# A change to a kernel

A Trainium2 kernel in raw Bass. Each change is traced through the code before it is run; then its result is given, and at the end why.

## The inputs

The reference program's inputs, by name, type and shape:

~~~text
x: float32 [32, 128, 128]
ctx_1024: float32 [32, 128, 128]
L0_attn_Wq: float32 [128, 1024]
L0_attn_Wk: float32 [128, 1024]
L0_attn_Wv: float32 [128, 1024]
L0_attn_Wo: float32 [1024, 128]
L0_attn_betas: float32 [1, 16, 1, 64]
L0_xattn_Wq: float32 [128, 128]
L0_xattn_Wk: float32 [128, 128]
L0_xattn_Wv: float32 [128, 128]
L0_ffn_Wg: float32 [128, 8]
L0_ffn_bg: float32 [8]
L0_ffn_W1: float32 [8, 128, 512]
L0_ffn_b1: float32 [8, 512]
L0_ffn_W2: float32 [8, 512, 128]
L0_ffn_b2: float32 [8, 128]
~~~

## The kernel

This version passes the check below. Parts that the changes do not touch are left out, as marked.

~~~python
from contextlib import ExitStack
import numpy as np
import concourse.bass as bass
from concourse import mybir
F32 = mybir.dt.float32
U32 = mybir.dt.uint32
ALU = mybir.AluOpType
ACT = mybir.ActivationFunctionType
X = mybir.AxisListType.X
P = 128
B = 32
D = 128
H = 16
SEG = 2
L = 64
DK = 64
C = 16
J = L // H
HF = C * DK
# ... lines 20 to 28 left out
def shape_constants():
    ident = np.eye(P, dtype=np.float32)
    tok = np.arange(P)
    head, seg = (tok % L) // J, tok // L
    same = head[:, None] == head[None, :]
    both = same.astype(np.float32)
    first = (same & (seg[:, None] == 0)).astype(np.float32)
    half = D // 2
    scale_vec = (np.arange(0, D, 2, dtype=np.float32) + np.float32(0.4 * D)) / np.float32(1.4 * D)
# ... lines 38 to 48 left out
    def row(values):
        return np.tile(np.asarray(values, np.float32).reshape(1, -1), (P, 1))
    iota = row(np.arange(E))
    below = (tok[:, None] < tok[None, :]).astype(np.float32)
    ones = np.ones((P, P), np.float32)
    upto = row(np.arange(E)[None, :] <= np.arange(E)[:, None])
    tile_at = row(np.arange(NT))
    full = row(P * np.arange(B))
    cols = [ident, both, first] + tabs + [decay, iota, below, ones, upto, tile_at, full]
    return np.ascontiguousarray(np.concatenate(cols, axis=1).astype(np.float32))
CONST_AT = {}
_at = 0
for _n, _w in (("ident", P), ("both", P), ("first", P), ("qcos", P), ("qsin", P), ("kcos", P), ("ksin", P),
               ("decay", P), ("iota", E), ("below", P), ("ones", P), ("upto", E * E),
               ("tile_at", NT), ("full", B)):
    CONST_AT[_n] = (_at, _at + _w)
    _at += _w
NCONST = _at
def run_steps(eng, step, n, peeled=1):
    for i in range(peeled):
        step(i, 0, True, i > 0)
        step(i, 1, True, True)
    with eng.Fori(peeled, n // 2) as i:
        step(i, 0, True, True)
        step(i, 1, True, True)
    if n % 2:
        step(n // 2, 0, True, True)
    step(n // 2, n % 2, False, True)
def is_step(t, *values):
    return isinstance(t, int) and t in values
def norm_act(act, n, ready, sq_ready):
    act.wait_ge(ready, 3)
    act.activation(n["dev"][:, :], n["var"][:, :], ACT.Sqrt).then_inc(sq_ready, 1)
def norm_dve(dve, stats, n, ready, sq_ready):
    mean, var, rstd, tmp = (n[k][:, :] for k in ("mean", "var", "rstd", "tmp"))
    def col(c):
        return stats[:, :, c:c + 1].rearrange("p b o -> p (b o)")
    dve.tensor_tensor(mean, col(1), col(4), ALU.add)
    dve.tensor_tensor(tmp, col(1), col(4), ALU.subtract)
    dve.tensor_tensor(var, col(2), col(5), ALU.add).then_inc(ready, 1)
    dve.wait_ge(ready, 1)
    dve.tensor_scalar(mean, mean, 0.5, None, ALU.mult)
    dve.tensor_scalar(var, var, 1.0 / D, EPS, ALU.mult, ALU.add)
    dve.scalar_tensor_tensor(rstd, tmp, 0.25, tmp, ALU.mult, ALU.mult).then_inc(ready, 1)
    dve.wait_ge(ready, 2)
    dve.tensor_tensor(var, var, rstd, ALU.add).then_inc(ready, 1)
    dve.wait_ge(sq_ready, 1)
    dve.reciprocal(rstd, n["dev"][:, :]).then_inc(ready, 1)
    dve.wait_ge(ready, 4)
    dve.tensor_tensor(tmp, rstd, rstd, ALU.mult).then_inc(ready, 1)
    dve.wait_ge(ready, 5)
    dve.tensor_tensor(tmp, tmp, var, ALU.mult).then_inc(ready, 1)
    dve.wait_ge(ready, 6)
    dve.tensor_scalar(tmp, tmp, -0.5, 1.5, ALU.mult, ALU.add).then_inc(ready, 1)
    dve.wait_ge(ready, 7)
    dve.tensor_tensor(rstd, rstd, tmp, ALU.mult).then_inc(ready, 1)
    dve.wait_ge(ready, 8)
def attention_phase(nc, consts, const, r_all, stats, x, Wq, Wk, Wv, Wo, betas, scratch_qv, scratch_v):
    with ExitStack() as ctx:
        def sb(name, shape):
            return ctx.enter_context(nc.sbuf_tensor(name, shape, F32))
        def sem(name):
            return ctx.enter_context(nc.semaphore(name))
# ... lines 112 to 118 stand in the diff
        ungate = sb("ungate", [P, DK])
        qk_tok = sb("qk_tok", [P, C, 2 * DK])
        e_qk = sb("e_qk", [P, C, 2 * DK])
        v_tok = sb("v_tok", [P, C, DK])
        qv_out = sb("qv_out", [P, C, 3 * DK])
        v_un = sb("v_un", [P, C, DK])
        k_sum = sb("k_sum", [P, DK])
        z = sb("z", [P, 2, DK])
        zg = sb("zg", [P, 2, DK])
        qT = sb("qT", [DK, P, C])
        kT = sb("kT", [DK, P, C])
        s_max = sb("s_max", [P, H])
        s_exp = sb("s_exp", [P, H, L])
        row_sum = sb("row_sum", [P, H])
        row_rec = sb("row_rec", [P, H])
        sq_sum = sb("sq_sum", [P, H])
        sq_rec = sb("sq_rec", [P, H])
        ps = sb("ps", [P, H, 2 * DK])
# ... lines 137 to 150 stand in the diff
        zc_ready, z_rec, z_ready = sem("zc_ready"), sem("z_rec"), sem("z_ready")
        vboth_ready, vfirst_ready, vun_ready = sem("vboth_ready"), sem("vfirst_ready"), sem("vun_ready")
        stored_qv, stored_v = sem("stored_qv"), sem("stored_v")
        qv_loaded = [sem(f"qv_loaded{i}") for i in range(2)]
        v_loaded = [sem(f"v_loaded{i}") for i in range(2)]
        turned, qT_evac, kT_evac = sem("turned"), sem("qT_evac"), sem("kT_evac")
        scored, maxed, shifted, exped = sem("scored"), sem("maxed"), sem("shifted"), sem("exped")
        row_summed, row_inv, p_ready = sem("row_summed"), sem("row_inv"), sem("p_ready")
        sq_summed, sq_inv, sqn_ready = sem("sq_summed"), sem("sq_inv"), sem("sqn_ready")
        ps_turned, psT_evac = sem("ps_turned"), sem("psT_evac")
        mem_ready, mem_evac = sem("mem_ready"), sem("mem_evac")
        att_ready, att_evac = sem("att_ready"), sem("att_evac")
        out_ready, res_ready = sem("out_ready"), sem("res_ready")
        NLOAD = 6
        block = ctx.enter_context(nc.Block())
        @block.sync
        def _(sp):
            sp.dma_start(r_all[:, :, :], x.rearrange("b p d -> p b d")).then_inc(loaded, 16)
            sp.dma_start(const[:, :], consts).then_inc(loaded, 16)
# ... lines 170 to 176 stand in the diff
                    return
                t = 2 * half + p
                sp.wait_ge(sq_ready, t + 1)
                sp.wait_ge(vboth_ready, t + 1)
                sp.wait_ge(vfirst_ready, t + 1)
                for n, w in ((0, 3 * DK), (1, 2 * DK)):
                    sp.dma_start(scratch_qv[bass.ds(t, 1), n * L:(n + 1) * L, :, 0:w].rearrange("o p c e -> (o p) c e"),
                                 qv_out[n * L:(n + 1) * L, :, 0:w]).then_inc(stored_qv, 16)
                sp.wait_ge(vun_ready, t + 1)
                sp.dma_start(scratch_v[bass.ds(t, 1)].rearrange("o p c e -> (o p) c e"), v_un[:, :, :]).then_inc(stored_v, 16)
                sp.wait_ge(stored_qv, 32 * (t + 1))
                for n, w in ((0, 3 * DK), (1, 2 * DK)):
                    src = scratch_qv[bass.ds(t, 1), n * L:(n + 1) * L, :, 0:w]
                    sp.dma_start(pos_qv[p][n * L:(n + 1) * L, :, 0:w],
                                 src.rearrange("o (h j) c e -> (o j c) h e", j=J)).then_inc(qv_loaded[p], 16)
# ... lines 192 to 198 stand in the diff
            for n in range(SEG):
                for j in range(J):
                    a = n * L + j
                    pool.dma_start(gate[a:a + L - J + 1:J, :], betas.rearrange("o h q v -> (o h q) v")).then_inc(beta_loaded, 16)
            def stage_x(t, p):
                if not (isinstance(t, int) and t < 2):
                    pool.wait_ge(v_proj, 2 * (t - 1))
                pool.tensor_copy(x_cur[p][:, :], xT[:, bass.ds(t, 1), :].rearrange("p o c -> p (o c)")).then_inc(x_staged, 1)
            pool.memset(xT[:, B:B + 1, :], 0.0).then_inc(x_pad, 1)
            pool.wait_ge(x_pad, 1)
            pool.wait_ge(xt_evac, B // 4)
            stage_x(0, 0)
            def step(half, p, one, two):
                t = 2 * half + p
                if one:
                    stage_x(t + 1, 1 - p)
                if two:
                    q = 1 - p
                    u = t - 1
                    pool.wait_ge(sq_inv, t)
                    if not (isinstance(u, int) and u == 0):
                        pool.wait_ge(ps_turned, 4 * u)
                    pool.tensor_tensor(ps[:, :, DK:], pos_qv[q][:, :, 0:DK],
                                       sq_rec[:, :].unsqueeze(2).to_broadcast([P, H, DK]), ALU.mult).then_inc(sqn_ready, 1)
                if one:
                    pool.wait_ge(v_evac, 2 * (t + 1))
                    pool.wait_ge(gate_ready, 2)
                    if not (isinstance(t, int) and t == 0):
                        pool.wait_ge(stored_v, 16 * t)
                        pool.wait_ge(stored_qv, 32 * t)
                    pool.tensor_tensor(v_un[:, :, :], v_tok[:, :, :],
                                       ungate[:, :].unsqueeze(1).to_broadcast([P, C, DK]), ALU.mult).then_inc(vun_ready, 1)
                    pool.wait_ge(z_ready, t + 1)
                    pool.tensor_tensor(qv_out[0:L, :, 2 * DK:], v_tok[0:L, :, :],
                                       zg[0:L, 1, :].unsqueeze(1).to_broadcast([L, C, DK]), ALU.mult).then_inc(vfirst_ready, 1)
                    for hh in range(2):
                        pool.wait_ge(row_inv, 2 * t + hh + 1)
                        if hh == 0 and not (isinstance(t, int) and t == 0):
                            pool.wait_ge(ps_turned, 4 * t)
                        s = slice(8 * hh, 8 * hh + 8)
                        pool.tensor_tensor(ps[:, s, 0:DK], s_exp[:, s, :],
                                           row_rec[:, s].unsqueeze(2).to_broadcast([P, 8, L]), ALU.mult).then_inc(p_ready, 1)
# ... lines 241 to 246 stand in the diff
                    last = pe.transpose(banks[g][:, i * P:(i + 1) * P], r_all[:, 4 * g + i, :], cst("ident"))
                last.then_inc(xt_ready, 1)
            def step(half, p, one, two):
                t = 2 * half + p
                u = t - 1
                first = isinstance(t, int) and t == 0
                second = isinstance(t, int) and t == 1
                if one:
                    xt_b = x_cur[p][:, :]
                    pe.wait_ge(x_staged, t + 1)
                    def project(w, hh, done):
# ... lines 258 to 264 stand in the diff
                    project(w_k, 1, k_proj)
# ... lines 266 to 296 stand in the diff
                            if not second:
                                pe.wait_ge(att_evac, 4 * (u - 1) + 3 + f)
# ... lines 299 to 342 stand in the diff
                                pe.matmul(score_bank[hh][:, 0:L], qT[:, tok:tok + 2 * J, :], kT[:, tok:tok + J, :],
                                          start=True, stop=True)
                            for n in range(1 if i == 0 else 0, SEG):
                                tok = n * L + J * (8 * hh + i)
                                last = pe.matmul(score_bank[hh][n * L:(n + 1) * L, i * L:(i + 1) * L],
                                                 qT[:, tok:tok + J, :], kT[:, tok:tok + J, :], start=True, stop=True)
                        last.then_inc(scored, 1)
                if two:
                    pe.wait_ge(att_evac, 4 * u + 4)
                    if one:
# ... lines 353 to 360 stand in the diff
        def _(act):
            act.wait_ge(beta_loaded, 16 * SEG * J)
            act.activation(gate[:, :], gate[:, :], ACT.Tanh, scale=0.5).then_inc(tanh_ready, 1)
            for g in range(B // 4):
                act.wait_ge(xt_ready, g + 1)
                act.activation(xT[:, 4 * g:4 * g + 4, :], banks[g][:, :].rearrange("p (b c) -> p b c", b=4), ACT.Copy).then_inc(xt_evac, 1)
            def step(half, p, one, two):
                t = 2 * half + p
                u = t - 1
                first = isinstance(t, int) and t == 0
                second = isinstance(t, int) and t == 1
                if one:
                    for slot, proj, evac in ((1, k_proj, k_evac), (0, q_proj, q_evac)):
                        s = slice(slot * DK, (slot + 1) * DK)
                        for hh in range(2):
                            act.wait_ge(proj, 2 * t + hh + 1)
                            if hh == 0 and slot == 1 and not first:
                                act.wait_ge(turned, 4 * t)
                                act.wait_ge(sq_ready, t)
                                act.wait_ge(k_summed, t)
                            c = slice(8 * hh, 8 * hh + 8)
# ... lines 382 to 394 stand in the diff
                        if hh == 0 and not first:
                            act.wait_ge(vboth_ready, t)
                            act.wait_ge(vfirst_ready, t)
                            act.wait_ge(vun_ready, t)
# ... lines 399 to 425 stand in the diff
                        s = slice(8 * hh, 8 * hh + 8)
                        act.activation(s_exp[:, s, :], s_exp[:, s, :], ACT.Exp, scale=float(SM_SCALE)).then_inc(exped, 1)
# ... lines 428 to 433 stand in the diff
            dve.tensor_scalar(gate[:, :], gate[:, :], 0.5, 0.5, ALU.mult, ALU.add).then_inc(gate_ready, 1)
            def step(half, p, one, two):
                t = 2 * half + p
                u = t - 1
                first = isinstance(t, int) and t == 0
                if one:
                    dve.wait_ge(k_evac, 2 * t + 2)
                    dve.tensor_scalar(e_qk[:, :, DK:], e_qk[:, :, DK:], 1.0, None, ALU.min).then_inc(exp_cut, 1)
                    dve.wait_ge(exp_cut, 2 * t + 1)
                    dve.scalar_tensor_tensor(e_qk[:, :, DK:], qk_tok[:, :, DK:], 1.0, e_qk[:, :, DK:],
                                             ALU.add, ALU.max).then_inc(sk_ready, 1)
                    dve.wait_ge(sk_ready, t + 1)
                    if not first:
                        dve.wait_ge(zc_ready, t)
                    dve.tensor_reduce(k_sum[:, :], e_qk[:, :, DK:].rearrange("p c k -> p k c"), X, ALU.add).then_inc(k_summed, 1)
                    dve.wait_ge(q_evac, 2 * t + 2)
                    dve.tensor_scalar(e_qk[:, :, 0:DK], e_qk[:, :, 0:DK], 1.0, None, ALU.min).then_inc(exp_cut, 1)
                    dve.wait_ge(exp_cut, 2 * t + 2)
                    if not first:
                        dve.wait_ge(stored_qv, 32 * t)
                    dve.scalar_tensor_tensor(qv_out[:, :, 0:DK], qk_tok[:, :, 0:DK], 1.0, e_qk[:, :, 0:DK],
                                             ALU.add, ALU.max).then_inc(sq_ready, 1)
# ... lines 456 to 462 stand in the diff
                        dve.wait_ge(vboth_ready, t)
                    dve.tensor_tensor(zg[:, :, :], z[:, :, :], gate[:, :].unsqueeze(1).to_broadcast([P, 2, DK]),
                                      ALU.mult).then_inc(z_ready, 1)
                    dve.wait_ge(z_ready, t + 1)
                    dve.wait_ge(v_evac, 2 * t + 2)
                    dve.tensor_tensor(qv_out[:, :, DK:2 * DK], v_tok[:, :, :],
                                      zg[:, 0, :].unsqueeze(1).to_broadcast([P, C, DK]), ALU.mult).then_inc(vboth_ready, 1)
                    for f in range(4):
                        dve.wait_ge(turned, 4 * t + f + 1)
                        if f == 0 and not first:
                            dve.wait_ge(scored, 2 * t)
                        dve.tensor_copy(kT[:, :, 4 * f:4 * f + 4],
                                        turn_bank[f % 2][DK:, :].rearrange("p (c s) -> p s c", c=4)).then_inc(kT_evac, 1)
                    for hh in range(2):
                        s = slice(8 * hh, 8 * hh + 8)
                        bank = score_bank[hh][:, :].rearrange("p (h t) -> p h t", h=8)
                        dve.wait_ge(scored, 2 * t + hh + 1)
                        dve.tensor_reduce(s_max[:, s], bank, X, ALU.max).then_inc(maxed, 1)
                        dve.wait_ge(maxed, 2 * t + hh + 1)
                        if not first:
                            dve.wait_ge(p_ready, 2 * t - 1 + hh)
                        dve.tensor_tensor(s_exp[:, s, :], bank, s_max[:, s].unsqueeze(2).to_broadcast([P, 8, L]),
                                          ALU.subtract).then_inc(shifted, 1)
                    for hh in range(2):
                        s = slice(8 * hh, 8 * hh + 8)
                        dve.wait_ge(exped, 2 * t + hh + 1)
                        dve.tensor_reduce(row_sum[:, s], s_exp[:, s, :], X, ALU.add).then_inc(row_summed, 1)
                        dve.wait_ge(row_summed, 2 * t + hh + 1)
                        dve.reciprocal(row_rec[:, s], row_sum[:, s]).then_inc(row_inv, 1)
                if two:
                    dve.wait_ge(out_ready, t)
                    rb = r_all[:, bass.ds(u, 1), :].rearrange("p o d -> p (o d)")
                    dve.tensor_tensor(rb, proj_bank[1][:, 0:D], rb, ALU.add).then_inc(res_ready, 1)
                    dve.wait_ge(res_ready, t)
                    dve.wait_ge(loaded, 16 * NLOAD)
                    dve.bn_stats(stats[:, bass.ds(u, 1), :].rearrange("p o d -> p (o d)"), rb)
                if one:
                    dve.wait_ge(qv_loaded[p], 32 * (half + 1))
                    if not first:
                        dve.wait_ge(sqn_ready, t)
                    dve.tensor_reduce(sq_sum[:, :], pos_qv[p][:, :, 0:DK], X, ALU.add).then_inc(sq_summed, 1)
                    dve.wait_ge(sq_summed, t + 1)
                    dve.reciprocal(sq_rec[:, :], sq_sum[:, :]).then_inc(sq_inv, 1)
            run_steps(dve, step, B)
def retention_phase(nc, const, r_all, stats, ctx_in, Wq, Wk, Wv, preload):
    with ExitStack() as ctx:
        def sb(name, shape):
            return ctx.enter_context(nc.sbuf_tensor(name, shape, F32))
        def sem(name):
            return ctx.enter_context(nc.semaphore(name))
        def cst(name):
            return const[:, CONST_AT[name][0]:CONST_AT[name][1]]
        def four(ap):
            return ap.unsqueeze(1).to_broadcast([P, G, P])
        wq, wk, wv = sb("r_wq", [P, D]), sb("r_wk", [P, D]), sb("r_wv", [P, D])
        wq_rot, wk_rot = sb("wq_rot", [P, D]), sb("wk_rot", [P, D])
        norm = {n: sb("r_" + n, [P, B]) for n in ("mean", "var", "dev", "rstd", "tmp")}
        x1 = [sb(f"x1_{i}", [P, G, D]) for i in range(2)]
        cx = [sb(f"cx_{i}", [P, G, D]) for i in range(2)]
        x1T, cxT = sb("x1T", [P, G, P]), sb("cxT", [P, G, P])
        q_cos, q_sin, k_cos, k_sin = (sb(n, [P, G, P]) for n in ("q_cos", "q_sin", "k_cos", "k_sin"))
        qh = [sb(f"qh{i}", [P, G, P]) for i in range(2)]
        kh = [sb(f"kh{i}", [P, G, P]) for i in range(2)]
        vh = [sb(f"vh{i}", [P, G, D]) for i in range(2)]
        sc = sb("sc", [P, G, P])
        zero = sb("zero", [P, D])
# ... lines 529 to 537 left out
        v_done, v_evac = sem("v_done"), sem("rv_evac")
        scored, decayed = sem("r_scored"), sem("decayed")
# ... lines 540 to 542 left out
        def _(sp):
# ... lines 544 to 554 left out
            for target, source in preload:
                if source is None:
                    source = zero[:, :].unsqueeze(1).to_broadcast([P, NT, D])
# ... lines 558 to 560 left out
        def _(pool):
            pool.memset(zero[:, :], 0.0).then_inc(zeroed, 1)
            def step(half, p, one, two):
                t = 2 * half + p
                if one:
                    pool.wait_ge(scaled, 4 * t + 2)
                    if not is_step(t, 0, 1):
                        pool.wait_ge(scored, t - 1)
# ... lines 569 to 573 left out
        def _(pe):
            def step(half, p, one, two):
# ... lines 576 to 578 left out
                hq = half if p == 1 else half - 1
                if one:
# ... lines 581 to 583 left out
                    for i in range(G):
                        last = pe.transpose(bank["cxt"][:, i * P:(i + 1) * P], cx[p][:, i, :], cst("ident"))
                    last.then_inc(cx_turned, 1)
                    pe.wait_ge(x1_ready, t + 1)
                    if not is_step(t, 0):
                        pe.wait_ge(v_evac, t)
                    for i in range(G):
                        last = pe.transpose(bank["x1t"][:, i * P:(i + 1) * P], x1[p][:, i, :], cst("ident"))
                    last.then_inc(x1_turned, 1)
                if two:
# ... lines 594 to 599 left out
                    last.then_inc(scored, 1)
                if one:
# ... lines 602 to 605 left out
                    for n, (name, w, src) in enumerate((("q", wq, x1T), ("qr", wq_rot, x1T), ("k", wk, cxT), ("kr", wk_rot, cxT))):
# ... lines 607 to 610 left out
                        pe.matmul(bank[name][:, :], w[:, :], src[:, :, :].rearrange("p g t -> p (g t)"),
# ... lines 612 to 615 left out
                if two:
                    pe.wait_ge(decayed, u + 1)
                    pe.wait_ge(v_evac, u + 1)
# ... lines 619 to 625 left out
        def _(act):
            norm_act(act, norm, dev_in, dev_out)
            def step(half, p, one, two):
                t = 2 * half + p
                if one:
# ... lines 631 to 633 left out
                    act.activation(cxT[:, :, :], bank["cxt"][:, :].rearrange("p (g t) -> p g t", g=G), ACT.Copy).then_inc(cxT_evac, 1)
                    act.wait_ge(x1_turned, t + 1)
                    act.activation(x1T[:, :, :], bank["x1t"][:, :].rearrange("p (g t) -> p g t", g=G), ACT.Copy).then_inc(x1T_evac, 1)
# ... lines 637 to 639 left out
                    act.activation(vh[p][:, :, :], bank["x1t"][:, :].rearrange("p (g t) -> p g t", g=G), ACT.Copy).then_inc(v_evac, 1)
            run_steps(act, step, NG)
        @block.vector
        def _(dve):
            norm_dve(dve, stats, norm, dev_in, dev_out)
            dve.wait_ge(w_loaded, 48)
            for w, rot in ((wq, wq_rot), (wk, wk_rot)):
                pairs = w[:, :].rearrange("p (i two) -> p i two", two=2)
                turned = rot[:, :].rearrange("p (i two) -> p i two", two=2)
                dve.tensor_scalar(turned[:, :, 0:1], pairs[:, :, 1:2], -1.0, None, ALU.mult).then_inc(rot_ready, 1)
                dve.tensor_copy(turned[:, :, 1:2], pairs[:, :, 0:1]).then_inc(rot_ready, 1)
            def step(half, p, one, two):
# ... lines 652 to 663 left out
                if two:
                    dve.wait_ge(scored, u + 1)
                    if not is_step(t, 1):
                        dve.wait_ge(out_done, u)
                    dve.tensor_tensor(sc[:, :, :], bank["score"][:, :].rearrange("p (g t) -> p g t", g=G), four(cst("decay")),
                                      ALU.mult).then_inc(decayed, 1)
                if one:
                    for n, (name, table, dst) in enumerate((("q", "qcos", q_cos), ("qr", "qsin", q_sin),
# ... lines 672 to 675 left out
                        dve.tensor_tensor(dst[:, :, :], bank[name][:, :].rearrange("p (g t) -> p g t", g=G), four(cst(table)),
# ... lines 677 to 689 left out
def gate_phase(nc, const, r_all, stats, top, place, tile_expert, w1b, Wg, bg, b1, sorted_x):
    with ExitStack() as ctx:
        def sb(name, shape):
            return ctx.enter_context(nc.sbuf_tensor(name, shape, F32))
        def sem(name):
            return ctx.enter_context(nc.semaphore(name))
        def cst(name):
            return const[:, CONST_AT[name][0]:CONST_AT[name][1]]
        wg, bg_rep = sb("wg", [P, E]), sb("bg_rep", [P, E])
        norm = {n: sb("g_" + n, [P, B]) for n in ("mean", "var", "dev", "rstd", "tmp")}
        x2 = [sb(f"x2_{i}", [P, G, D]) for i in range(2)]
# ... lines 701 to 707 left out
        after, expert_f = sb("after", [P, NT, E - 1]), sb("expert_f", [P, NT])
# ... lines 709 to 726 left out
        def _(pe):
            pe.wait_ge(w_loaded, 48)
            pe.transpose(b1_bank[:, 0:E * FT], b1_rows[:, :], cst("ident")[0:E * FT, 0:E * FT]).then_inc(b1_turned, 1)
            def step(half, p, one, two):
# ... lines 731 to 733 left out
                if one:
# ... lines 735 to 737 left out
                    for i in range(G):
                        last = pe.transpose(turn[p][:, i * P:(i + 1) * P], x2[p][:, i, :], cst("ident"))
# ... lines 740 to 748 left out
            pe.matmul(rank_bank[:, 0, :, :].rearrange("p b e -> p (b e)"), cst("below"), flat, start=True, stop=True)
            pe.matmul(rank_bank[:, 1, :, :].rearrange("p b e -> p (b e)"), cst("ones"), flat, start=True, stop=True).then_inc(ranked, 1)
        @block.scalar
        def _(act):
            norm_act(act, norm, dev_in, dev_out)
            def step(half, p, one, two):
                t = 2 * half + p
                if one:
# ... lines 757 to 759 left out
                    act.activation(x2T[p][:, :, :], turn[p][:, :].rearrange("p (g t) -> p g t", g=G), ACT.Copy).then_inc(x2T_evac, 1)
# ... lines 761 to 778 left out
        def _(dve):
# ... lines 780 to 803 left out
            iota = cst("iota").unsqueeze(1).to_broadcast([P, B, E])
# ... lines 805 to 811 left out
            dve.reciprocal(inv[:, :], total[:, :]).then_inc(done, 1)
# ... lines 813 to 838 left out
            dve.tensor_tensor(is_full[:, :, :], upto[:, B - 1, :].unsqueeze(2).to_broadcast([P, E, B]),
                              cst("full").unsqueeze(1).to_broadcast([P, E, B]), ALU.is_gt).then_inc(done, 1)
# ... lines 841 to 846 left out
            dve.tensor_tensor(by_expert[:, :, :], tiles[:, :].unsqueeze(1).to_broadcast([P, E, E]),
                              cst("upto").rearrange("p (e f) -> p e f", f=E), ALU.mult).then_inc(done, 1)
# ... lines 849 to 852 left out
            dve.tensor_tensor(after[:, :, :], cst("tile_at").unsqueeze(2).to_broadcast([P, NT, E - 1]),
# ... lines 854 to 866 left out
def expert_phase(nc, const, w1b, w2, b2r, tile_expert, sorted_x, sorted_y):
    with ExitStack() as ctx:
        def sb(name, shape):
            return ctx.enter_context(nc.sbuf_tensor(name, shape, F32))
        def sem(name):
            return ctx.enter_context(nc.semaphore(name))
# ... lines 873 to 876 left out
        ident = const[:, CONST_AT["ident"][0]:CONST_AT["ident"][1]]
        xs = sb("xs", [P, NT + 1, D])
        x_cur, xT, w1_cur = two("e_x", [P, D]), two("e_xT", [P, P]), two("w1_cur", [P, HID + FT])
        hT, y = two("hT", [P, FT, P]), two("y", [P, D])
        turn_bank, y_bank = banks("e_turn"), banks("y_bank")
# ... lines 882 to 884 left out
        pad_done, x_staged, turned, xT_evac = sem("pad_done"), sem("e_x_staged"), sem("e_turned"), sem("e_xT_evac")
# ... lines 886 to 907 left out
        def _(pool):
            def stage(t, p):
                if not is_step(t, 0, 1):
                    pool.wait_ge(turned, t - 1)
                pool.tensor_copy(x_cur[p][:, :], xs[:, bass.ds(t, 1), :].rearrange("p o d -> p (o d)")).then_inc(x_staged, 1)
# ... lines 913 to 922 left out
        def _(pe):
            def turn(t, p):
                pe.wait_ge(x_staged, t + 1)
                if not is_step(t, 0, 1):
                    pe.wait_ge(xT_evac, t - 1)
                pe.transpose(turn_bank[p][:, 0:P], x_cur[p][:, :], ident).then_inc(turned, 1)
            turn(0, 0)
            def step(half, p, one, two):
# ... lines 931 to 943 left out
                if two:
# ... lines 945 to 948 left out
                    for f in range(FT):
                        last = pe.matmul(y_bank[q][:, 0:D], hT[q][:, f, :],
# ... lines 951 to 969 left out
        def _(dve):
# ... lines 971 to 975 left out
            def evac(t, p):
                dve.wait_ge(turned, t + 1)
                dve.tensor_copy(xT[p][:, :], turn_bank[p][:, 0:P]).then_inc(xT_evac, 1)
            stage(0, 0)
            evac(0, 0)
            def step(half, p, one, two):
# ... lines 982 to 987 left out
                if two:
# ... lines 989 to 992 left out
                    dve.tensor_tensor(y[q][:, :], y_bank[q][:, 0:D], b2r[:, bass.ds(e, 1), :].rearrange("p o d -> p (o d)"),
                                      ALU.add).then_inc(y_added, 1)
            run_steps(dve, step, NT, peeled=2)
def finish_phase(nc, r_all, stats, top, place, sorted_y, out):
    with ExitStack() as ctx:
        def sb(name, shape):
            return ctx.enter_context(nc.sbuf_tensor(name, shape, F32))
        def sem(name):
            return ctx.enter_context(nc.semaphore(name))
        y_tok = sb("y_tok", [P, B, D])
        norm = {n: sb("o_" + n, [P, B]) for n in ("mean", "var", "dev", "rstd", "tmp")}
        o = [sb(f"o_{i}", [P, G, D]) for i in range(2)]
# ... lines 1005 to 1044 left out
def build(nc, x, context, Wq, Wk, Wv, Wo, betas, xWq, xWk, xWv, Wg, bg, W1, b1, W2, b2, consts, out):
    with ExitStack() as ctx:
        const = ctx.enter_context(nc.sbuf_tensor("const", [P, NCONST], F32))
        r_all = ctx.enter_context(nc.sbuf_tensor("r_all", [P, B, D], F32))
        stats = ctx.enter_context(nc.sbuf_tensor("stats", [P, B, 6], F32))
        scratch_qv = nc.dram_tensor("scratch_qv", (B, P, C, 3 * DK), F32, kind="Internal").ap()
        scratch_v = nc.dram_tensor("scratch_v", (B, P, C, DK), F32, kind="Internal").ap()
        sorted_x = nc.dram_tensor("sorted_x", (NT * P, D), F32, kind="Internal").ap()
        sorted_y = nc.dram_tensor("sorted_y", (NT * P, D), F32, kind="Internal").ap()
        attention_phase(nc, consts, const, r_all, stats, x, Wq, Wk, Wv, Wo, betas, scratch_qv, scratch_v)
        w1b = ctx.enter_context(nc.sbuf_tensor("w1b", [P, E, HID + FT], F32))
        w2 = ctx.enter_context(nc.sbuf_tensor("w2", [P, E, FT, D], F32))
        b2r = ctx.enter_context(nc.sbuf_tensor("b2r", [P, E, D], F32))
# ... lines 1058 to 1060 left out
        preload = ((sorted_x.rearrange("(t p) d -> p t d", p=P), None),
                   (w1b[:, :, 0:HID], W1.rearrange("e d h -> d e h")),
                   (w2[:, :, :, :], W2.rearrange("e (f p) d -> p e f d", p=P)),
                   (b2r[:, :, :], b2.rearrange("(o e) d -> o e d", o=1).to_broadcast([P, E, D])))
# ... lines 1065 to 1071 left out
def kernel(**inputs):
# ... lines 1073 to 1085 left out
    args.append(nc.dram_tensor("out_0_dram", (B, P, D), F32, kind="ExternalOutput").ap())
# ... lines 1087 to 1089 left out
~~~

## The check

Each version is built for the chip and then run in the instruction-level simulator with its race detector on. The run must end, and the outputs must be finite and agree with the reference within bounds. A version can fail by a data race, a semaphore race, a deadlock, NaN or inf, wrong values, a read of memory that it has not written, or a refusal by the build. The simulator fills memory that was never written with NaN and refuses most reads of bytes that still belong to an earlier tile.

## Change 1, to the kernel above

~~~diff
--- before.py
+++ after.py
@@ -112,7 +112,7 @@
         def cst(name):
             return const[:, CONST_AT[name][0]:CONST_AT[name][1]]
         w_k, w_q, w_v = sb("w_k", [P, HF]), sb("w_q", [P, HF]), sb("w_v", [P, HF])
-        w_o = sb("w_o", [DK, C, D])
+        w_o = sb("w_o", [P, C // 2, D])
         xT = sb("xT", [P, B + 1, P])
         x_cur = [sb(f"x_cur{i}", [P, P]) for i in range(2)]
         gate = sb("gate", [P, DK])
@@ -137,14 +137,14 @@
         psT = sb("psT", [P, H, P])
         pos_qv = [sb(f"pos_qv{i}", [P, H, 3 * DK]) for i in range(2)]
         lhs = [sb(f"lhs{i}", [P, SEG, H, DK]) for i in range(2)]
-        attT = sb("attT", [DK, C, P])
+        attT = sb("attT", [P, C // 2, P])
         banks = [ctx.enter_context(nc.psum_tensor(f"bank{i}", [P, BANK], F32)) for i in range(8)]
         proj_bank, turn_bank, score_bank, mix_bank = banks[0:2], banks[2:4], banks[4:6], banks[6:8]
         loaded = sem("loaded")
         beta_loaded = sem("beta_loaded")
         xt_ready, xt_evac = sem("xt_ready"), sem("xt_evac")
         tanh_ready, gate_ready = sem("tanh_ready"), sem("gate_ready")
-        x_pad, x_staged = sem("x_pad"), sem("x_staged")
+        x_pad, v_pad, x_staged = sem("x_pad"), sem("v_pad"), sem("x_staged")
         k_proj, q_proj, v_proj = sem("k_proj"), sem("q_proj"), sem("v_proj")
         k_evac, q_evac, v_evac = sem("k_evac"), sem("q_evac"), sem("v_evac")
         exp_cut, sk_ready, sq_ready, k_summed = sem("exp_cut"), sem("sk_ready"), sem("sq_ready"), sem("k_summed")
@@ -170,7 +170,7 @@
             sp.dma_start(w_k[:, :], Wk).then_inc(loaded, 16)
             sp.dma_start(w_q[:, :], Wq).then_inc(loaded, 16)
             sp.dma_start(w_v[:, :], Wv).then_inc(loaded, 16)
-            sp.dma_start(w_o[:, :, :], Wo.rearrange("(c v) m -> v c m", v=DK)).then_inc(loaded, 16)
+            sp.dma_start(w_o[:, :, :], Wo.rearrange("(c p) m -> p c m", p=P)).then_inc(loaded, 16)
             stored = 0
             def step(half, p, one, two):
                 if not one:
@@ -192,7 +192,7 @@
                 sp.wait_ge(stored_v, 16 * (t + 1))
                 for n in range(SEG):
                     src = scratch_v[bass.ds(t, 1), n * L:(n + 1) * L]
-                    sp.dma_start(lhs[p][0:L, n, :, :], src.rearrange("o (h j) c e -> (o j c) h e", j=J)).then_inc(v_loaded[p], 16)
+                    sp.dma_start(lhs[p][0:L, 1 - n, :, :], src.rearrange("o (h j) c e -> (o j c) h e", j=J)).then_inc(v_loaded[p], 16)
             run_steps(sp, step, B)
         @block.gpsimd
         def _(pool):
@@ -241,6 +241,7 @@
             run_steps(pool, step, B)
         @block.tensor
         def _(pe):
+            pe.wait_ge(v_pad, 2)
             pe.wait_ge(loaded, 16 * NLOAD)
             for g in range(B // 4):
                 for i in range(4):
@@ -258,7 +259,7 @@
                         pe.matmul(proj_bank[hh][:, :], xt_b, w[:, hh * BANK:(hh + 1) * BANK],
                                   start=True, stop=True).then_inc(done, 1)
                     if not first:
-                        pe.wait_ge(z_rec, t)
+                        pe.wait_ge(v_evac, 2 * t - 1)
                     project(w_k, 0, k_proj)
                     if not first and not second:
                         pe.wait_ge(res_ready, t - 1)
@@ -266,31 +267,62 @@
                     for hh in range(2):
                         pe.wait_ge(k_evac, 2 * t + hh + 1)
                         project(w_q, hh, q_proj)
-                if two:
-                    for f in range(4):
-                        if f < 2:
-                            pe.wait_ge(qT_evac, 4 * u + 3 + f)
-                            pe.wait_ge(kT_evac, 4 * u + 3 + f)
-                        else:
-                            pe.wait_ge(psT_evac, 4 * u + f - 1)
-                        if f == 0:
-                            pe.wait_ge(sqn_ready, t)
-                        if f % 2 == 0:
-                            pe.wait_ge(p_ready, 2 * u + f // 2 + 1)
-                        for i in range(4):
-                            last = pe.transpose(turn_bank[f % 2][:, i * P:(i + 1) * P], ps[:, 4 * f + i, :], cst("ident"))
-                        last.then_inc(ps_turned, 1)
+                def turn_ps(f):
+                    if f < 2:
+                        pe.wait_ge(qT_evac, 4 * u + 3 + f)
+                        pe.wait_ge(kT_evac, 4 * u + 3 + f)
+                    else:
+                        pe.wait_ge(psT_evac, 4 * u + f - 1)
+                    if f == 0:
+                        pe.wait_ge(sqn_ready, t)
+                    if f % 2 == 0:
+                        pe.wait_ge(p_ready, 2 * u + f // 2 + 1)
+                    for i in range(4):
+                        last = pe.transpose(turn_bank[f % 2][:, i * P:(i + 1) * P], ps[:, 4 * f + i, :], cst("ident"))
+                    last.then_inc(ps_turned, 1)
+                def turn_qk(f):
+                    if f < 2:
+                        if two:
+                            pe.wait_ge(psT_evac, 4 * u + 3 + f)
+                    else:
+                        pe.wait_ge(qT_evac, 4 * t + f - 1)
+                        pe.wait_ge(kT_evac, 4 * t + f - 1)
+                    if f == 0:
+                        pe.wait_ge(k_evac, 2 * t + 2)
+                        pe.wait_ge(q_evac, 2 * t + 2)
+                    for i in range(4):
+                        last = pe.transpose(turn_bank[f % 2][:, i * P:(i + 1) * P], qk_tok[:, 4 * f + i, :], cst("ident"))
+                    last.then_inc(turned, 1)
+                def attend(f):
+                    n, hh = f // 2, f % 2
+                    if f == 0:
+                        pe.wait_ge(v_loaded[q], 32 * (hq + 1))
+                        pe.wait_ge(psT_evac, 4 * u + 4)
+                        pe.wait_ge(mem_evac, 4 * u + 4)
+                    if f >= 2:
+                        pe.wait_ge(att_evac, 4 * u + f - 1)
+                    for i in range(8):
+                        h = 8 * hh + i
+                        last = pe.matmul(mix_bank[f % 2][0:DK, i * L:(i + 1) * L], lhs[q][:, 1 - n, h, :],
+                                         psT[:, h, n * L:(n + 1) * L], start=True, stop=True)
+                    last.then_inc(att_ready, 1)
+                q = 1 - p
+                hq = half if p == 1 else half - 1
+                if two:
+                    turn_ps(0)
+                    turn_ps(1)
                 if one:
                     for hh in range(2):
                         pe.wait_ge(q_evac, 2 * t + hh + 1)
                         project(w_v, hh, v_proj)
                     pe.wait_ge(k_summed, t + 1)
-                    pe.wait_ge(v_evac, 2 * t + 1)
-                    pe.matmul(proj_bank[0][:, 0:DK], cst("both"), k_sum[:, :], start=True, stop=True)
-                    pe.matmul(proj_bank[0][:, DK:2 * DK], cst("first"), k_sum[:, :], start=True, stop=True).then_inc(zc_ready, 1)
-                if two:
-                    q = 1 - p
-                    hq = half if p == 1 else half - 1
+                    if not first:
+                        pe.wait_ge(shifted, 2 * t - 1)
+                    pe.matmul(score_bank[0][:, 0:DK], cst("both"), k_sum[:, :], start=True, stop=True)
+                    pe.matmul(score_bank[0][:, DK:2 * DK], cst("first"), k_sum[:, :], start=True, stop=True).then_inc(zc_ready, 1)
+                if two:
+                    turn_ps(2)
+                    turn_ps(3)
                     pe.wait_ge(qv_loaded[q], 32 * (hq + 1))
                     for f in range(4):
                         if f < 2:
@@ -299,44 +331,24 @@
                         else:
                             pe.wait_ge(mem_evac, 4 * u + f - 1)
                         for i in range(4):
-                            for n, k, vs in ((1, P, slice(DK, 2 * DK)), (0, L, slice(2 * DK, 3 * DK))):
-                                h, at = 4 * f + i, n * 4 * DK + i * DK
-                                last = pe.matmul(mix_bank[f % 2][DK:, at:at + DK], pos_qv[q][0:k, h, 0:DK],
-                                                 pos_qv[q][0:k, h, vs], start=True, stop=True)
+                            last = pe.matmul(mix_bank[f % 2][DK:, i * P:(i + 1) * P], pos_qv[q][:, 4 * f + i, 0:DK],
+                                             pos_qv[q][:, 4 * f + i, DK:], start=True, stop=True)
                         last.then_inc(mem_ready, 1)
-                if one:
-                    for f in range(4):
-                        if f < 2:
-                            if two:
-                                pe.wait_ge(psT_evac, 4 * u + 3 + f)
-                        else:
-                            pe.wait_ge(qT_evac, 4 * t + f - 1)
-                            pe.wait_ge(kT_evac, 4 * t + f - 1)
-                        if f == 0:
-                            pe.wait_ge(k_evac, 2 * t + 2)
-                            pe.wait_ge(q_evac, 2 * t + 2)
-                        for i in range(4):
-                            last = pe.transpose(turn_bank[f % 2][:, i * P:(i + 1) * P], qk_tok[:, 4 * f + i, :], cst("ident"))
-                        last.then_inc(turned, 1)
-                if two:
-                    pe.wait_ge(v_loaded[q], 32 * (hq + 1))
-                    pe.wait_ge(psT_evac, 4 * u + 4)
-                    pe.wait_ge(mem_evac, 4 * u + 4)
-                    for f in range(4):
-                        n, hh = f // 2, f % 2
-                        if f >= 2:
-                            pe.wait_ge(att_evac, 4 * u + f - 1)
-                        for i in range(8):
-                            h = 8 * hh + i
-                            last = pe.matmul(mix_bank[f % 2][0:DK, i * L:(i + 1) * L], lhs[q][:, n, h, :],
-                                             psT[:, h, n * L:(n + 1) * L], start=True, stop=True)
-                        last.then_inc(att_ready, 1)
+                for f in (0, 2):
+                    if one:
+                        turn_qk(f)
+                        turn_qk(f + 1)
+                    if two:
+                        attend(f)
+                        attend(f + 1)
                 if one:
                     pe.wait_ge(qT_evac, 4 * t + 4)
                     pe.wait_ge(kT_evac, 4 * t + 4)
                     for hh in range(2):
-                        if not first:
-                            pe.wait_ge(shifted, 2 * t - 1 + hh)
+                        if hh == 0:
+                            pe.wait_ge(z_rec, t + 1)
+                        elif not first:
+                            pe.wait_ge(shifted, 2 * t)
                         for i in range(8):
                             if i == 0:
                                 tok = J * 8 * hh
@@ -353,8 +365,8 @@
                         pe.wait_ge(v_evac, 2 * t + 2)
                     else:
                         pe.wait_ge(res_ready, t - 1)
-                    for c in range(C):
-                        last = pe.matmul(proj_bank[1][:, 0:D], attT[:, c, :], w_o[:, c, :], start=(c == 0), stop=(c == C - 1))
+                    for c in range(C // 2):
+                        last = pe.matmul(proj_bank[1][:, 0:D], attT[:, c, :], w_o[:, c, :], start=(c == 0), stop=(c == C // 2 - 1))
                     last.then_inc(out_ready, 1)
             run_steps(pe, step, B)
         @block.scalar
@@ -382,13 +394,31 @@
                             bank = proj_bank[hh][:, :].rearrange("p (c k) -> p c k", c=8)
                             act.activation(e_qk[:, c, s], bank, ACT.Exp)
                             act.activation(qk_tok[:, c, s], bank, ACT.Copy).then_inc(evac, 1)
-                if two:
-                    for f in range(4):
-                        act.wait_ge(ps_turned, 4 * u + f + 1)
-                        if f == 0 and not second:
-                            act.wait_ge(att_ready, 4 * u)
-                        act.activation(psT[:, 4 * f:4 * f + 4, :], turn_bank[f % 2][:, :].rearrange("p (h s) -> p h s", h=4),
-                                       ACT.Copy).then_inc(psT_evac, 1)
+                def evac_ps(f):
+                    act.wait_ge(ps_turned, 4 * u + f + 1)
+                    if f == 0 and not second:
+                        act.wait_ge(att_ready, 4 * u)
+                    act.activation(psT[:, 4 * f:4 * f + 4, :], turn_bank[f % 2][:, :].rearrange("p (h s) -> p h s", h=4),
+                                   ACT.Copy).then_inc(psT_evac, 1)
+                def evac_q(f):
+                    act.wait_ge(turned, 4 * t + f + 1)
+                    if f == 0 and not first:
+                        act.wait_ge(scored, 2 * t)
+                    act.activation(qT[:, :, 4 * f:4 * f + 4],
+                                   turn_bank[f % 2][0:DK, :].rearrange("p (c s) -> p s c", c=4), ACT.Copy).then_inc(qT_evac, 1)
+                def evac_att(f):
+                    n, hh = f // 2, f % 2
+                    act.wait_ge(att_ready, 4 * u + f + 1)
+                    if f == 0 and not second:
+                        act.wait_ge(out_ready, u)
+                    at = n * L + hh * 32
+                    src = mix_bank[f % 2][0:DK, :].rearrange("p (t c two) -> p two c t", c=C // 2, two=2)
+                    for odd in range(2):
+                        last = act.activation(attT[odd * DK:(odd + 1) * DK, :, at:at + 32], src[:, odd, :, :], ACT.Copy)
+                    last.then_inc(att_evac, 1)
+                if two:
+                    evac_ps(0)
+                    evac_ps(1)
                 if one:
                     for hh in range(2):
                         act.wait_ge(v_proj, 2 * t + hh + 1)
@@ -399,27 +429,20 @@
                         act.activation(v_tok[:, 8 * hh:8 * hh + 8, :], proj_bank[hh][:, :].rearrange("p (c k) -> p c k", c=8),
                                        ACT.Copy).then_inc(v_evac, 1)
                 if two:
+                    evac_ps(2)
+                    evac_ps(3)
                     q = 1 - p
                     for f in range(4):
                         act.wait_ge(mem_ready, 4 * u + f + 1)
-                        act.activation(lhs[q][DK:, :, 4 * f:4 * f + 4, :],
-                                       mix_bank[f % 2][DK:, :].rearrange("p (n h k) -> p n h k", n=SEG, h=4), ACT.Copy).then_inc(mem_evac, 1)
-                if one:
-                    for f in range(4):
-                        act.wait_ge(turned, 4 * t + f + 1)
-                        if f == 0 and not first:
-                            act.wait_ge(scored, 2 * t)
-                        act.activation(qT[:, :, 4 * f:4 * f + 4],
-                                       turn_bank[f % 2][0:DK, :].rearrange("p (c s) -> p s c", c=4), ACT.Copy).then_inc(qT_evac, 1)
-                if two:
-                    for f in range(4):
-                        n, hh = f // 2, f % 2
-                        act.wait_ge(att_ready, 4 * u + f + 1)
-                        if f == 0 and not second:
-                            act.wait_ge(out_ready, u)
-                        at = n * L + hh * 32
-                        act.activation(attT[:, :, at:at + 32],
-                                       mix_bank[f % 2][0:DK, :].rearrange("p (t c) -> p c t", c=C), ACT.Copy).then_inc(att_evac, 1)
+                        act.activation(lhs[q][DK:, :, 4 * f:4 * f + 4, :].rearrange("p n h k -> p h n k"),
+                                       mix_bank[f % 2][DK:, :].rearrange("p (h n k) -> p h n k", n=SEG, h=4), ACT.Copy).then_inc(mem_evac, 1)
+                for f in (0, 2):
+                    if one:
+                        evac_q(f)
+                        evac_q(f + 1)
+                    if two:
+                        evac_att(f)
+                        evac_att(f + 1)
                 if one:
                     for hh in range(2):
                         act.wait_ge(shifted, 2 * t + hh + 1)
@@ -428,6 +451,8 @@
             run_steps(act, step, B)
         @block.vector
         def _(dve):
+            for i in range(2):
+                dve.memset(pos_qv[i][L:, :, 2 * DK:], 0.0).then_inc(v_pad, 1)
             dve.wait_ge(tanh_ready, 1)
             dve.tensor_scalar(ungate[:, :], gate[:, :], -0.5, 0.5, ALU.mult, ALU.add).then_inc(gate_ready, 1)
             dve.wait_ge(gate_ready, 1)
@@ -456,7 +481,7 @@
                     dve.wait_ge(zc_ready, t + 1)
                     if not first:
                         dve.wait_ge(z_ready, t)
-                    dve.reciprocal(z[:, :, :], proj_bank[0][:, 0:2 * DK].rearrange("p (a k) -> p a k", a=2)).then_inc(z_rec, 1)
+                    dve.reciprocal(z[:, :, :], score_bank[0][:, 0:2 * DK].rearrange("p (a k) -> p a k", a=2)).then_inc(z_rec, 1)
                     dve.wait_ge(z_rec, t + 1)
                     if not first:
                         dve.wait_ge(vfirst_ready, t)
~~~

### Trace

1. The diff, hunk by hunk.
 - `w_o` becomes `[P, C // 2, D]`, `attT` `[P, C // 2, P]`, semaphore `v_pad` is new, and the `Wo` load pattern changes.
 - SP loads segment n of `v_un` into `lhs` slot `1 - n`.
 - PE waits `v_pad >= 2`; the wait before `project(w_k, 0, ...)` becomes `v_evac >= 2t-1`.
 - PE blocks become `turn_ps`, `turn_qk`, `attend` and are interleaved; the k-sum products move from `proj_bank[0]` to `score_bank[0]`; the mem products merge into one matmul per head; the score and output loops change.
 - ACT blocks become `evac_ps`, `evac_q`, `evac_att`, with a new `attT` layout and `lhs` copy order.
 - DVE adds two memsets of `pos_qv` and reads z from `score_bank[0]`.

2. `w_o` and `attT`. Row c'*64+v of `Wo`, with c' = 2c+odd, lands at partition odd*64+v, block c. `evac_att` splits the columns as `(t c two)` with 8*2 = 16 per token and 32 tokens, and writes `attT[odd * DK:(odd + 1) * DK, :, at:at + 32]`, so c' = 2c+odd again. Token ranges n*64+hh*32 for the four f give 0, 32, 64, 96. The output loop sums 8 products of K = 128 instead of 16 of K = 64, the same terms. For odd = 1 the input starts at partition 0 and the output at 64; both are legal quadrant starts, and the DVE copy into `kT` moves 64 to 0 in the same manner. The Trainium skill does not state a refusal for such a shift on ScalarE. Space shrinks by 4 KiB for each of the two buffers.

3. Do both halves of `attT` stand behind `att_evac`? Only the second activation increments. ScalarE is strict FIFO by the Trainium skill's PSUM page, and the printed pair `act.activation(e_qk...)`, `act.activation(qk_tok...).then_inc(evac, 1)` relies on the same order across engines. `attend(2)` waits `att_evac >= 4u+1`, and both reads of bank 0 precede that count. The output products wait `4u+4`. `evac_att(0)` waits `out_ready >= u` before overwriting, so the previous output has been read.

4. The merged mem product. Old: segment 1 used `DK:2*DK` over 128 rows, segment 0 used `2*DK:3*DK` over 64 rows. New: one matmul has columns 0-63 both, 64-127 first, over 128 rows. Who writes `pos_qv[64:, :, 128:192]`? The n = 1 load has w = 128, so it never touches these bytes; `dve.memset(pos_qv[i][L:, :, 2 * DK:], 0.0)` does, for i = 0 and 1, and PE waits `v_pad >= 2` first of all. Only DVE increments `v_pad`, and it totals 2. Zeros add nothing, so the sum over 64 rows is kept. Each output range is a single start/stop product, so cleared bits in the bank harm nothing. The bytes are defined and in place on every trip.

5. Slot order. The bank now reads `(h n k)` with n = 0 meaning both. `lhs[q][DK:, ...].rearrange("p n h k -> p h n k")` puts both in slot 0 and first in slot 1. SP puts segment 1 in slot 0 and segment 0 in slot 1, and `attend` reads `lhs[q][:, 1 - n, h, :]`. Segment 1 meets both, segment 0 meets first, as before.

6. z in `score_bank[0]`. PE writes columns 0:128 in trip t after `shifted >= 2t-1`. Trip t-1 raises `shifted` to 2(t-1)+1 = 2t-1 after its half 0, so DVE has finished its max and subtract reads of that bank; t = 0 has no earlier DVE reader. DVE reads after `zc_ready >= t+1` and raises `z_rec` to t+1, and half 0 of the scores waits `z_rec >= t+1`. Half 1 waits `shifted >= 2t`, the last read of `score_bank[1]`. For t = 5 the values are 9, 6, 6, 10. No two engines meet in one bank.

7. Is `proj_bank` still guarded without the old `z_rec` wait? Its bank 0 now has the v evacuation as last reader; half 0 of trip t-1 brings `v_evac` to 2t-1, the waited value. Bank 1 waits `res_ready >= t-1` from t = 2. At t = 1 there is no output yet, and the last reader is v half 1 of trip 0. PE passed `qT_evac >= 4` at the scores of trip 0, and ACT issues `evac_q` after both v evacuations, so `v_evac` is 2 by then. That question closes too.

8. Circular waits. PE in a full trip: k, q, ps 0-1, v, z, ps 2-3, mem, qk 0-1, att 0-1, qk 2-3, att 2-3, scores, out. ACT: k, q, ps 0-1, v, ps 2-3, mem, q 0-1, att 0-1, q 2-3, att 2-3, exp. The orders agree item by item. `turn_ps(2)` needs `psT_evac >= 4u+1`, given by `evac_ps(0)`. `turn_qk(2)` needs `qT_evac` and `kT_evac >= 4t+1`; ACT gives the first before it waits for attention, and DVE gives the second after z and `vboth_ready`, which need only `zc_ready` and `v_evac`, both earlier on PE. `attend(2)` needs `att_evac >= 4u+1`, issued before `evac_q(2)`. `turn_ps(0)` needs `sqn_ready >= t` and `p_ready >= 2u+1`: Pool takes `sq_inv >= t` from the end of DVE's previous trip. Trip 0 runs only the `one` parts and trip 32 only the `two` parts, in the same order.

9. Buffer reuse under the new order. Turn banks: `turn_ps(0)` waits `4u+3`, the count after f = 2 on bank 0; `turn_qk(0)` waits `psT_evac >= 4u+3`. Mix banks: the printed wait `att_evac >= 4*(u-1)+3+f` guards mem; `attend(0)` takes `mem_evac >= 4u+4`, which covers attend 1 as well. `psT` is overwritten after `att_ready >= 4u`.

10. `pos_qv[p]` and `lhs[p]` are reloaded by SP in trip t with no direct wait on PE. Their previous use is in trip t-1, where ACT waits every `mem_ready` and `att_ready`. ACT's v evacuation of trip t follows, then DVE's `vboth_ready` of t+1, which SP waits. The interleave leaves all of that inside trip t-1, so the chain holds. Pool's read of `pos_qv` in trip t-1 precedes its `vfirst_ready` of trip t, which SP also waits.

11. Names: on PE `q` and `hq` are set before `turn_ps`, `turn_qk` or `attend` is called, and `u`, `t`, `second` exist in the PE and ACT steps.

12. No fault has been found. The riskiest new access is the z product in `score_bank[0]`, closed by `pe.wait_ge(shifted, 2 * t - 1)` before it and `pe.wait_ge(z_rec, t + 1)` after it. Some doubt is left for the partition-shifted ScalarE write. The forecast is a pass.

Verdict before the run: it passes the check (chance of passing: 89 in 100).

### Result

The version passed the check.

## Why change 1 passed

A near version failed with a data race:

~~~text
RaceCondition: Serialization hazard (Pool instruction with Q7 core 4 writing SBUF partitions 64-79 then Pool instruction with Q7 core 0 writing SBUF partitions 64-79): the earlier instruction is Pool instruction #13 and engine Pool is only synchronized with Pool instructions through #4 when the current instruction issues; two Q7 cores both reading, or both writing, the same 16 SBUF partitions at the same time can corrupt data and hang the Pool engine (seen on trn2 hardware). Make the Pool engine wait for the earlier instruction's completion before it issues the current one.
Earlier instruction:
[cut]
~~~

From that version to this one:

~~~diff
--- before.py
+++ after.py
@@ -145,5 +145,5 @@
         xt_ready, xt_evac = sem("xt_ready"), sem("xt_evac")
         tanh_ready, gate_ready = sem("tanh_ready"), sem("gate_ready")
-        x_pad, x_staged = sem("x_pad"), sem("x_staged")
+        x_pad, v_pad, x_staged = sem("x_pad"), sem("v_pad"), sem("x_staged")
         k_proj, q_proj, v_proj = sem("k_proj"), sem("q_proj"), sem("v_proj")
         k_evac, q_evac, v_evac = sem("k_evac"), sem("q_evac"), sem("v_evac")
@@ -206,7 +206,5 @@
                 pool.tensor_copy(x_cur[p][:, :], xT[:, bass.ds(t, 1), :].rearrange("p o c -> p (o c)")).then_inc(x_staged, 1)
             pool.memset(xT[:, B:B + 1, :], 0.0).then_inc(x_pad, 1)
-            for i in range(2):
-                pool.memset(pos_qv[i][L:, :, 2 * DK:], 0.0).then_inc(x_pad, 1)
-            pool.wait_ge(x_pad, 3)
+            pool.wait_ge(x_pad, 1)
             pool.wait_ge(xt_evac, B // 4)
             stage_x(0, 0)
@@ -244,4 +242,5 @@
         @block.tensor
         def _(pe):
+            pe.wait_ge(v_pad, 2)
             pe.wait_ge(loaded, 16 * NLOAD)
             for g in range(B // 4):
@@ -453,4 +452,6 @@
         @block.vector
         def _(dve):
+            for i in range(2):
+                dve.memset(pos_qv[i][L:, :, 2 * DK:], 0.0).then_inc(v_pad, 1)
             dve.wait_ge(tanh_ready, 1)
             dve.tensor_scalar(ungate[:, :], gate[:, :], -0.5, 0.5, ALU.mult, ALU.add).then_inc(gate_ready, 1)
~~~

The new matmul reads `pos_qv[q][:, 4 * f + i, DK:]`, so the block `[L:, :, 2 * DK:]`, which the n = 1 load (`w` of `2 * DK`) never fills, must be zeroed first. The easiest place to break was the engine doing it.

The near version zeroed it on Pool: `pool.memset(xT[:, B:B + 1, :], 0.0)`, then two `pool.memset(pos_qv[i][L:, :, 2 * DK:], 0.0)`, with `pool.wait_ge(x_pad, 3)` only after all three. The rule comes from the message: two Q7 cores must not both write the same 16 partitions at the same time. Cores count from the operand's start, so partitions 64-79 belong to core 4 in an operand starting at 0 and to core 0 in one starting at 64. The message names core 4, then core 0. The likely pair is the `xT` memset, Pool instruction #13, and the first `pos_qv` memset; Pool was synchronized only through #4.

Here `dve.memset(pos_qv[i][L:, :, 2 * DK:], 0.0).then_inc(v_pad, 1)` takes the start at 64 off Pool. The printed Pool compute operands all start at partition 0, so each core keeps its own partitions. `pe.wait_ge(v_pad, 2)` orders both memsets before any PE read.

The trace in hindsight. The forecast was right. Step 4 decided it for the data: it found the DVE memsets, the total of 2 and the PE wait. No step asked why Pool does not write that block, so the Q7 hazard was not weighed; step 12 ranked the z product as riskiest.

Step 8 is false in "which need only `zc_ready` and `v_evac`": the code also prints `dve.wait_ge(z_ready, t)`, `dve.wait_ge(vfirst_ready, t)` and `dve.wait_ge(vboth_ready, t)` there. Those counts come from trip t-1, so no cycle follows.

The other recounted values hold, among them 9, 6, 6, 10 for t = 5. The pass settles, for build and simulator, the doubt about the shifted ScalarE write; a chip is not run.

To carry over. When a change adds a Pool write to a partition sub-range, count the Q7 cores from that operand's start and check for a completion wait between it and a neighbouring Pool instruction that starts elsewhere on the same partitions; if another engine does the write, check its semaphore against the first reader.
